# Two mixture-of-experts layers over 32 positions, with gated residuals

A Trainium2 kernel in raw Bass, and a series of changes to it. Each change is traced through the code, then its result is given.

The 32 positions are worked in eight blocks of 512 columns (`BW`), first through layer zero (five mixed and three proprio blocks, 70 pairs of hidden chunks) and then through layer one (six pairs a block: two shared, four routed). The tensor engine multiplies in three terms from high and low halves of weights and activations, into PSUM tensors `z`, `y` and `m`. The scalar engine applies the activations into `h` and makes high halves `hhi`, the vector engine forms `hlo`, applies gates and closes blocks, the pool engine adds weighted parts and finishes the gates, and the sync queue moves data. Counting semaphores order the engines: `z_ready` counts first-layer chunks, `h_ready`, `split_done` and `mm2_done` count pairs. Layer-one gates are turned into `gT`, written to DRAM and spread back into two alternating wide buffers, one per block parity.

## The inputs

The reference program's inputs, by name, type and shape:

~~~text
x: float32 [128, 32, 128]
cond_1024: float32 [128, 128]
L0_cond_gate_w: float32 [384, 4]
L0_cond_gate_b: float32 [4]
L0_cond_time_w: float32 [128, 8]
L0_cond_time_b: float32 [8]
L0_cond_ew1: float32 [4, 128, 512]
L0_cond_eb1: float32 [4, 512]
L0_cond_ew2: float32 [4, 512, 128]
L0_cond_eb2: float32 [4, 128]
L0_cond_sw1: float32 [128, 512]
L0_cond_sb1: float32 [512]
L0_cond_sw2: float32 [512, 128]
L0_cond_sb2: float32 [128]
L1_cond_router_W: float32 [256, 8]
L1_cond_router_bias: float32 [8]
L1_cond_w1: float32 [128, 256]
L1_cond_w3: float32 [128, 256]
L1_cond_w2: float32 [256, 128]
L1_cond_W1e: float32 [8, 128, 128]
L1_cond_W2e: float32 [8, 128, 128]
~~~

## The kernel

This version passes the check below. Parts that the changes do not touch are left out, as marked.

~~~python
from contextlib import ExitStack
import concourse.bass as bass
from concourse import mybir
ALU = mybir.AluOpType
ACT = mybir.ActivationFunctionType
AX = mybir.AxisListType.X
F32 = mybir.dt.float32
F32R = mybir.dt.float32r
BF16 = mybir.dt.bfloat16
P = 128
L = 32
LH = L // 3
LP = L - 2 * LH
E0, H0 = 4, 512
C0 = H0 // P
SH = E0
E1, HS1 = 8, 256
C1 = HS1 // P
TB = 4
BW = TB * P
HW = BW // 2
NB = L // TB
NBM = 2 * LH // TB
NBP = NB - NBM
BIG = 3.0e38
WHOLE = {e: [(e, 0, BW)] for e in (0, 1, 2, 3, SH)}
BOTH = [(1, 0, HW), (2, HW, BW)]
JOBS = {"mixed": [WHOLE[SH], WHOLE[0], WHOLE[3], BOTH],
        "proprio": [WHOLE[SH], WHOLE[0], WHOLE[1], WHOLE[2], WHOLE[3]]}
L0_PAIRS = 2 * (NBM * 4 + NBP * 5)
RUN = 2 * TB
RUNS = L // RUN
LATE_TURN = 3
PEELED = LATE_TURN + 1
EARLY = L - RUN
# ... lines 36 to 42 left out
W_ORDER = ((SH, 1), (0, 1), (SH, 2), (0, 2), (3, 0), (1, 0), (2, 0))
W_COLUMNS = {0: slice(0, 2 * H0), 1: slice(0, H0), 2: slice(H0, 2 * H0)}
class Block:
    def __init__(self, kind, start, step=0, first=False, of_parity=None):
        self.kind, self.first, self.parity = kind, first, start % 2
        self.of_parity = start // 2 if of_parity is None else of_parity
# ... lines 49 to 65 left out
    def shifted(self, by):
        at = self.at + by * BW
        return slice(at, at + BW) if isinstance(self.at, int) else bass.ds(at, BW)
def l0_last_adds(kind):
    return len(JOBS[kind]) - 1
def build(nc, x, cond, gate_w, gate_b, time_w, time_b, ew1, eb1, ew2, eb2, sw1, sb1, sw2, sb2,
          router_W, router_bias, w1, w3, w2, W1e, W2e, out):
    ctx = ExitStack()
    with ctx:
        def sb(name, shape, dt=F32):
            return ctx.enter_context(nc.sbuf_tensor("sb_" + name, shape, dt))
        def sem(name):
            return ctx.enter_context(nc.semaphore(name))
        z = ctx.enter_context(nc.psum_tensor("ps_z", [P, 4, BW], F32))
        y = ctx.enter_context(nc.psum_tensor("ps_y", [P, 2, BW], F32))
        m = ctx.enter_context(nc.psum_tensor("ps_m", [P, 2, BW], F32))
# ... lines 82 to 100 left out
        vrow = sb("vrow", [1, 20])
        gw = sb("gw", [P, 3, E0])
        tw = sb("tw", [P, 2 * E0])
        rw = sb("rw", [P, 2, E1])
        rsplit = sb("rsplit", [P, 2, E1], F32R)
        cnat = sb("cnat", [P, P])
        csig = sb("csig", [P, 2, P])
        silu = sb("silu", [P, P])
        cT = sb("cT", [P, 2, P])
        sums = sb("sums", [P, 5, P])
        warm = sb("warm", [P, 2])
        agg = sb("agg", [P, 3, P])
        aggT = sb("aggT", [P, 3, P])
        rows = sb("rows", [P, 24])
        g0 = sb("g0", [P, 8, E0])
        g0s = sb("g0s", [P, 6])
        wbe = sb("wbe", [P, E0])
        wT = sb("wT", [E0, P])
        wdiag = sb("wdiag", [E0, E0, P])
        wmask = sb("wmask", [E0, 3, P])
        wb = sb("wb", [P, E0, P])
        base = sb("base", [P, 3, P])
        g1 = sb("g1", [P, 5, L, E1])
        g1s = sb("g1s", [P, 5, L])
        gates = sb("gates", [P, NB, E1, TB])
        gT = sb("gT", [RUN * E1, RUNS, P])
        raw_flat = raw[:, :, :].rearrange("p e n -> p (e n)")
        wide_gates = [xnat[:, :, :].rearrange("p l d -> p (l d)"), raw_flat[:, 0:E1 * BW]]
        x2T = raw_flat[:, E1 * BW:(E1 + 1) * BW]
        ostage = raw_flat[:, (E1 + 1) * BW:(E1 + 2) * BW].rearrange("p (t d) -> p t d", t=TB)
        gates_row = nc.dram_tensor("gates_row", [NB, E1 * BW], F32, kind="Internal").ap()
        x_in, rows_in, gates_in = sem("x_in"), sem("rows_in"), sem("gates_in")
        xnat_in = [sem(f"xnat_in{k}") for k in range(3)]
        c_in, b_in = sem("c_in"), sem("b_in")
        w_in = [[sem(f"w{k}_in{e}") for k in (1, 2)] for e in range(E0 + 1)]
        v_in = sem("v_in")
        consts, warm_ready = sem("consts"), sem("warm_ready")
        x_turned = sem("x_turned")
        xhi_done, xT_done = sem("xhi_done"), sem("xT_done")
        x_ready = sem("x_ready")
# ... lines 141 to 177 left out
        def hw(tensor):
            return tensor[:, 0:2 * LH, :].rearrange("p (s l) d -> p s l d", s=2)
        def part_of(b, j):
            return x2T if b.first and j == 1 else part[:, j % 2, :]
        @block.sync
        def _(sp):
            def mixed(tensor, at):
                return hw(tensor)[:, :, bass.ds(at, TB // 2), :]
            def weights(e, layer):
                src = (sw1, sw2)[layer - 1] if e == SH else (ew1, ew2)[layer - 1][e]
                if layer == 2:
                    src = src.rearrange("(c h) d -> h c d", c=C0)
                sp.dma_start(raw[:, e, W_COLUMNS[layer]], src).then_inc(w_in[e][layer - 1], 16)
# ... lines 191 to 207 left out
            staged = xstage[:, :, :].rearrange("p (s l) d -> p s l d", s=2)
            sp.dma_start(staged, mixed(x, TB)).then_inc(x_in, 16)
            sp.wait_ge(w_ready, len(W_ORDER))
            for at, n, src in ((O_W1, HS1, w1), (O_W3, HS1, w3),
                               (O_W2, C1 * P, w2.rearrange("(c h) d -> h c d", c=C1)),
                               (O_W1E, E1 * P, W1e.rearrange("e c h -> c e h")),
                               (O_W2E, E1 * P, W2e.rearrange("e h d -> h e d"))):
                sp.dma_start(raw1[:, at:at + n], src).then_inc(v_in, 16)
            with sp.Fori(0, NBM - 3) as r:
                sp.wait_ge(x_turned, r + 3)
                sp.dma_start(staged, mixed(x, r * 2 + 6)).then_inc(x_in, 16)
            with sp.Fori(0, NBP) as r:
                sp.wait_ge(x_turned, r + NBM)
                sp.dma_start(xstage[:, :, :], x[:, bass.ds(r * TB + 2 * LH, TB), :]).then_inc(x_in, 16)
            def write_gates(k0, k1, number):
                sp.wait_ge(gT_ready, number)
                rows = gates_row.rearrange("b (r s) -> (b r) s", s=P).rearrange("(k r) s -> r k s", k=RUNS)
                sp.dma_start(rows[:, k0:k1, :], gT[:, k0:k1, :]).then_inc(row_written, 16)
                sp.wait_ge(row_written, 16 * number)
            def spread_gates(n):
                row = gates_row[n:n + 1, :].to_broadcast([P, E1 * BW])
                sp.dma_start(wide_gates[n % 2], row).then_inc(wide_in[n % 2], 16)
            def store(n):
                sp.wait_ge(bank_read, n + 1)
                for half, at in ((0, n * 2), (2, n * 2 + LH)) if n < NBM else ((0, n * TB), (2, n * TB + 2)):
                    sp.dma_start(out[:, at:at + 2, :], ostage[:, half:half + 2, :]).then_inc(stored, 16)
# ... lines 234 to 246 left out
        def _(pool):
# ... lines 248 to 254 left out
            def diagonal(tile):
                return pool.affine_select(out=tile[:, :], in_=tile[:, :], compare_op=ALU.not_equal, fill=1.0,
                                          base=0, pattern=[[-1, P]], channel_multiplier=1)
# ... lines 258 to 264 left out
            def x_lo(b, columns, number):
                pool.wait_ge(xhi_done, number)
                pool.tensor_tensor(xlo[:, columns], xT[:, columns], xhi[:, columns].bitcast(F32),
                                   ALU.subtract).then_inc(x_ready, 1)
            def w_lo(n):
                e, columns = W_ORDER[n][0], W_COLUMNS[W_ORDER[n][1]]
                pool.wait_ge(w_hi_done, n + 1)
                pool.tensor_tensor(wlo[:, e, columns], raw[:, e, columns], whi[:, e, columns].bitcast(F32),
                                   ALU.subtract).then_inc(w_ready, 1)
            def v_lo(n):
                at, end = L1_PIECES[n]
                pool.wait_ge(v_hi_done, n + 1)
                pool.tensor_tensor(vlo[:, at:end], raw1[:, at:end], vhi[:, at:end].bitcast(F32),
                                   ALU.subtract).then_inc(v_ready, 1)
            def add_base(b):
                pool.wait_ge(y_used, b.index + 1)
# ... lines 281 to 286 left out
                else:
                    other = base[:, 2, :].unsqueeze(1).to_broadcast([P, TB, P])
                    own = acc[:, :].rearrange("p (b c) -> p b c", b=TB)
                pool.tensor_tensor(own, own, other, ALU.add).then_inc(base_added, 1)
            def add_part(b, j):
                pool.wait_ge(part_ready, b.adds + j)
                if b.first:
                    pool.wait_ge(*((y_used, 1) if j == 1 else (adds_done, 1) if j == 2 else (base_added, 1)))
                elif j == 1:
                    pool.wait_ge(base_added, b.index + 1)
# ... lines 297 to 299 left out
            def weight_part(b, j):
                pool.wait_ge(part_ready, j)
                pool.wait_ge(wb_ready, 1)
                own = part_of(b, j).rearrange("p (b c) -> p b c", b=TB)
                weights = wb[:, JOBS[b.kind][j][0][0], :].unsqueeze(1).to_broadcast([P, TB, P])
                pool.tensor_tensor(own, own, weights, ALU.mult).then_inc(part_weighted, 1)
                pool.wait_ge(part_weighted, j)
            def l0_block(b, next_x, hooks=None):
                if b.first:
                    x_lo(b, b.shifted(1), 2)
                    for j in (1, 2):
                        weight_part(b, j)
                        add_part(b, j)
                    add_base(b)
                    add_part(b, 3)
                    return
                for j in range(len(JOBS[b.kind])):
                    if j == 0:
                        add_base(b)
                    else:
                        add_part(b, j)
                    if j == 1 and next_x:
                        x_lo(b, b.shifted(1), b.index + 2)
                    if hooks:
                        hooks(j)
            steps = [0]
            def link(ins):
                steps[0] += 1
                ins.then_inc(pool_step, 1)
                pool.wait_ge(pool_step, steps[0])
            def finish_gates(n0, n1, number):
                at, shape = slice(n0 * TB, n1 * TB), [P, (n1 - n0) * TB, E1]
                work, chosen, low = (g1[:, k, at, :] for k in (2, 3, 4))
                inverse, half = (g1s[:, k, at].unsqueeze(2).to_broadcast(shape) for k in (2, 4))
                pool.wait_ge(gates_scaled, number)
                link(pool.tensor_tensor(work, work, inverse, ALU.mult))
                link(pool.tensor_tensor(low, chosen, half, ALU.mult))
                pool.tensor_tensor(gates[:, n0:n1, :, :].rearrange("p b e t -> p b t e"),
                                   work.rearrange("p (b t) e -> p b t e", t=TB),
                                   low.rearrange("p (b t) e -> p b t e", t=TB), ALU.add).then_inc(gates_ready, 1)
            for n in range(len(W_ORDER)):
                w_lo(n)
            l0_block(Block("mixed", 0, first=True), True)
            with pool.Fori(0, NBM - 1) as r:
                l0_block(Block("mixed", 1, r), True)
            l0_block(Block("proprio", NBM), True)
            l0_block(Block("proprio", NBM + 1), True, lambda j: v_lo(j - 1) if 1 <= j <= 3 else None)
            l0_block(Block("proprio", NB - 1), False, lambda j: finish_gates(0, EARLY // TB, 1) if j == 2 else None)
            finish_gates(EARLY // TB, NB, 2)
        @block.scalar
        def _(act):
            def x_hi(columns, number):
                act.wait_ge(xT_done, number)
                act.activation(xhi[:, columns], xT[:, columns], ACT.Copy).then_inc(xhi_done, 1)
            def w_hi(n):
                e, layer = W_ORDER[n]
                for k in (1, 2) if layer == 0 else (layer,):
                    act.wait_ge(w_in[e][k - 1], 16)
                columns = W_COLUMNS[layer]
                act.activation(whi[:, e, columns], raw[:, e, columns], ACT.Copy).then_inc(w_hi_done, 1)
            def hidden_l0(b, p):
                buf = p % 2
                for j in range(2):
                    c = 2 * (p % 2) + j
                    act.wait_ge(z_ready, b.pairs * 2 + (2 * p + j + 1))
                    if j == 0 and not (b.first and p < 2):
                        act.wait_ge(split_done, b.pairs + (p - 1))
                    for e, lo, hi in JOBS[b.kind][p // 2]:
                        last = act.activation(h[:, buf, j, lo:hi], z[:, 2 * buf + j, lo:hi],
                                              ACT.Gelu_apprx_tanh, bias=bT[:, C0 * e + c:C0 * e + c + 1])
                last.then_inc(h_ready, 1)
                if p % 2 == 0:
                    act.wait_ge(h_ready, b.pairs + (p + 1))
                    if not (b.first and p < 2):
                        act.wait_ge(mm2_done, b.pairs + (p - 1))
                    act.activation(hhi[:, buf, :, :], h[:, buf, :, :], ACT.Copy).then_inc(hi_act, 1)
            def l0_block(b, next_x, hooks=None):
                for p in range(2 * len(JOBS[b.kind])):
                    hidden_l0(b, p)
                    if p == 4 and next_x:
                        x_hi(b.shifted(1), b.index + 2)
                    if hooks:
                        hooks(p)
# ... lines 383 to 389 left out
            def sixth_hooks(p):
                if p < 3:
                    at, end = L1_PIECES[p]
                    act.wait_ge(v_in, 16 * 5)
                    act.activation(vhi[:, at:end], raw1[:, at:end], ACT.Copy).then_inc(v_hi_done, 1)
                if p == 4:
                    exp_router(0, EARLY, 1)
            def last_hooks(p):
                if p == 9:
                    act.activation(warm[:, 1:2], warm[:, 0:1], ACT.Gelu)
                    turned_gates(0, RUNS - 1, 1)
            def exp_router(t0, t1, number):
                act.wait_ge(logits1_ready, number)
                act.activation(g1[:, 1, t0:t1, :], g1[:, 0, t0:t1, :], ACT.Exp, scale=-1.0).then_inc(exp1, 1)
            def gated_hi(b, p, before):
                for j in range(2):
                    n = b.chunks + (2 * (p - 2) + j + 1 - (E1 if before else 0))
                    act.wait_ge(gated, n)
                    if j == 0:
                        act.wait_ge(mm2_done, b.pairs + (p - 1 - (L1_PAIRS if before else 0)))
                    act.activation(hhi[:, p % 2, j, :], h[:, p % 2, j, :], ACT.Copy).then_inc(ghi_done, 1)
            def copy_out(number):
                act.wait_ge(out_turned, number)
                if not (isinstance(number, int) and number == 1):
                    act.wait_ge(stored, (number - 1) * 32)
                act.activation(ostage, y[:, 1, :].rearrange("p (t d) -> p t d", t=TB),
                               ACT.Copy).then_inc(bank_read, 1)
            def shared_chunk_hi(b, p):
                act.wait_ge(swiglu, b.shared + (p + 1))
                act.wait_ge(mm2_done, b.pairs + (p - 1))
                act.activation(hhi[:, p, 0, :], h[:, p, 0, :], ACT.Copy).then_inc(shared_hi, 1)
            def l1_block(b, hooks=None):
                for p in range(L1_PAIRS):
                    buf = p % 2
                    if p == 0 and not b.first:
                        gated_hi(b, L1_PAIRS - 1, True)
                    if p > 2:
                        gated_hi(b, p - 1, False)
                    act.wait_ge(split_done, b.pairs + (p - 1))
                    if p < C1:
                        act.wait_ge(z_ready, b.pairs * 2 + (2 * p + 1))
                        act.activation(h[:, buf, 0, :], z[:, 2 * buf, :], ACT.Tanh, scale=0.5).then_inc(h_ready, 1)
                    else:
                        act.wait_ge(z_ready, b.pairs * 2 + (2 * p + 2))
                        act.activation(h[:, buf, :, :], z[:, 2 * buf:2 * buf + 2, :], ACT.Gelu).then_inc(h_ready, 1)
                    if p == 1:
                        shared_chunk_hi(b, 0)
                        shared_chunk_hi(b, 1)
                    if p == 3 and not b.first:
                        copy_out(b.index)
                    if hooks:
                        hooks(p)
            def turned_gates(k0, k1, number):
                act.wait_ge(g_turned, number)
                src = m[0:RUN * E1, 0, 0:(k1 - k0) * P].rearrange("p (k s) -> p k s", s=P)
                act.activation(gT[:, k0:k1, :], src, ACT.Copy).then_inc(gT_ready, 1)
            act.wait_ge(warm_ready, 1)
            act.activation(warm[:, 1:2], warm[:, 0:1], ACT.Gelu_apprx_tanh)
            act.wait_ge(c_in, 16)
            act.activation(csig[:, 0, :], cnat[:, :], ACT.Tanh, scale=0.5).then_inc(c_tanh, 1)
            w_hi(0)
            x_hi(slice(0, BW), 1)
# ... lines 452 to 458 left out
            l0_block(Block("proprio", NBM + 1), True, sixth_hooks)
            l0_block(Block("proprio", NB - 1), False, last_hooks)
            def early_hooks(k):
                def hooks(p):
                    if p == L1_PAIRS - 1 and k == LATE_TURN:
                        turned_gates(RUNS - 1, RUNS, 2)
                    if k == 1 and p == 5:
                        exp_router(EARLY, L, 2)
                return hooks
            for k in range(PEELED):
                l1_block(Block("l1", k, first=k == 0), early_hooks(k))
            with act.Fori(0, NB - PEELED) as r:
                l1_block(Block("l1", PEELED, r))
            gated_hi(Block("l1", NB), L1_PAIRS - 1, True)
            copy_out(NB)
        @block.tensor
        def _(pe):
            def three(dst, hi, lo, rhs_hi, rhs_lo, start, stop, **kw):
                pe.matmul(dst, hi, rhs_hi, start=start, stop=False, **kw)
                pe.matmul(dst, lo, rhs_hi, start=False, stop=False, **kw)
                return pe.matmul(dst, hi, rhs_lo, start=False, stop=stop, **kw)
            def turn_x(number, positions=None):
                if positions is None:
                    pe.wait_ge(wb_ready, 2)
                    pe.wait_ge(x_in, number * 16 - 32)
                    pe.wait_ge(xT_done, number - 1)
                for t in range(TB):
                    src = xstage[:, t, :] if positions is None else xnat[:, positions[t], :]
                    last = pe.transpose(m[:, 0, t * P:(t + 1) * P], src, ident[:, :])
                last.then_inc(x_turned, 1)
            def first_layer_l0(b, p, by=0):
                buf = p % 2
                if not (b.first and p < 2 and not by):
                    pe.wait_ge(h_ready, b.pairs + (p - 1))
                if p == 0:
                    pe.wait_ge(x_ready, b.index + 1)
                for j in range(2):
                    c = 2 * (p % 2) + j
                    for e, lo, hi in JOBS[b.kind][p // 2]:
                        cols = bass.ds(b.at + lo, hi - lo)
                        last = three(z[:, 2 * buf + j, lo:hi], whi[:, e, c * P:(c + 1) * P],
                                     wlo[:, e, c * P:(c + 1) * P], xhi[:, cols], xlo[:, cols], True, True)
                    last.then_inc(z_ready, 1)
            def second_layer_l0(b, p):
                n_jobs = len(JOBS[b.kind])
                j0, buf = p // 2, p % 2
                bank = (n_jobs - 1 - j0) % 2
                pe.wait_ge(split_done, b.pairs + (p + 1))
                if p % 2 == 0:
                    if j0 == 2:
# ... lines 509 to 514 left out
                for j in range(2):
                    c = 2 * (p % 2) + j
                    for n, (e, lo, hi) in enumerate(segments):
                        at = H0 + c * P
                        last = three(y[:, bank, lo:hi], whi[:, e, at:at + P], wlo[:, e, at:at + P],
                                     hhi[:, buf, j, lo:hi], hlo[:, buf, j, lo:hi],
                                     c == 0 and n == 0, c == C0 - 1, skip_group_check=len(segments) > 1)
                last.then_inc(mm2_done, 1)
            def l0_block(b, following, next_x, hooks=None):
                n = 2 * len(JOBS[b.kind])
                for p in range(n):
                    if b.first and p % 2 == 0 and p + 2 < n:
                        pe.wait_ge(w_ready, {0: 2, 2: 5, 4: 7}[p])
                    if p + 2 < n:
                        first_layer_l0(b, p + 2)
                    else:
                        following(p + 2 - n)
                    if b.first and p in (0, 2):
                        pe.wait_ge(w_ready, 3 if p == 0 else 4)
                    second_layer_l0(b, p)
                    if p == 1 and b.first:
                        pe.wait_ge(xT_done, 1)
                        turn_x(2, (2, 3, LH + 2, LH + 3))
                    elif p == 1 and next_x:
                        turn_x(b.index + 2)
                    if hooks:
                        hooks(p)
            def turn_cond():
                pe.wait_ge(silu_ready, 1)
                pe.transpose(m[:, 1, 0:P], silu[:, :], ident[:, :])
                pe.transpose(m[:, 1, P:2 * P], cnat[:, :], ident[:, :]).then_inc(c_turned, 1)
# ... lines 546 to 552 left out
            def gate_means():
                pe.wait_ge(rows_ready, 1)
                pe.wait_ge(agg_ready, 2)
                for j in range(3):
                    last = pe.transpose(m[:, 1, j * P:(j + 1) * P], agg[:, j, :], ident[:, :])
                last.then_inc(agg_turned, 1)
            def gate_logits():
                pe.wait_ge(gates_in, 16 * 2)
                pe.wait_ge(aggT_ready, 2)
                for j in range(3):
                    pe.matmul(m[:, 1, 408:412], aggT[:, j, :], gw[:, j, :], start=j == 0, stop=False)
                pe.matmul(m[:, 1, 408:412], ones[0:1, :], vrow[:, 0:4], start=False, stop=True).then_inc(logits0, 1)
            def first_hooks(p):
                if p == 0:
# ... lines 567 to 581 left out
            def route(block, dst, first):
                pe.wait_ge(x1_ready, 2 * (block + 1))
                for t in range(block * TB, (block + 1) * TB):
                    at = slice(t * P, (t + 1) * P)
                    to = (t - first) * 2 * E1
                    pe.matmul(dst[:, to:to + 2 * E1], xhi[:, at], rsplit[:, :, :].rearrange("p k e -> p (k e)"),
                              start=True, stop=False, skip_group_check=True)
                    last = pe.matmul(dst[:, to:to + E1], xlo[:, at], rsplit[:, 0, :],
                                     start=False, stop=True, skip_group_check=True)
                return last
            def turn_gates(k0, k1, number):
                pe.wait_ge(gates_ready, number)
                for k in range(k0, k1):
                    last = pe.transpose(m[0:RUN * E1, 0, (k - k0) * P:(k - k0 + 1) * P],
                                        gates[:, 2 * k:2 * k + 2, :, :].rearrange("p b e t -> p (b e t)"), ident[:, :])
                last.then_inc(g_turned, 1)
            def fifth_hooks(p):
                if p == 2:
                    pe.wait_ge(r_ready, 2)
                if 2 <= p < 2 + NBM:
                    route(p - 2, m[:, 1, :], 0)
            def sixth_hooks(p):
                if p == 2:
                    route(NBM, m[:, 1, :], 0).then_inc(logits1, 1)
            def last_hooks(p):
                if p == 8:
                    pe.wait_ge(xT_done, NB)
                    turn_gates(0, RUNS - 1, 1)
            def first_layer_l1(b, p):
                buf = p % 2
                if p in (2, 3):
                    pe.wait_ge(swiglu, b.shared + (p - 1))
                else:
                    pe.wait_ge(h_ready, b.pairs + (p - 1))
                if b.first and p in (0, 2):
                    pe.wait_ge(v_ready, 1 if p == 0 else 2)
                if p < 2:
                    offsets = (O_W1 + p * P, O_W3 + p * P)
                else:
                    offsets = tuple(O_W1E + (2 * (p - 2) + j) * P for j in range(2))
                for j, at in enumerate(offsets):
                    three(z[:, 2 * buf + j, :], vhi[:, at:at + P], vlo[:, at:at + P],
                          xhi[:, b.columns], xlo[:, b.columns], True, True).then_inc(z_ready, 1)
            def second_layer_l1(b, p):
                buf = p % 2
                if p == 2 and b.first:
                    pe.wait_ge(v_ready, 3)
                if p == 0 and b.first:
                    pe.wait_ge(part_ready, L0_PARTS)
                elif p == 0:
                    pe.wait_ge(y_used, b.index + NB)
                pe.wait_ge(split_done, b.pairs + (p + 1))
                if p < 2:
                    at = O_W2 + p * P
                    last = three(y[:, 0, :], vhi[:, at:at + P], vlo[:, at:at + P],
                                 hhi[:, buf, 0, :], hlo[:, buf, 0, :], p == 0, False)
                else:
                    for j in range(2):
                        at = O_W2E + (2 * (p - 2) + j) * P
                        last = three(y[:, 0, :], vhi[:, at:at + P], vlo[:, at:at + P],
                                     hhi[:, buf, j, :], hlo[:, buf, j, :], False, p == L1_PAIRS - 1 and j == 1)
                last.then_inc(mm2_done, 1)
            def turn_out(number):
                pe.wait_ge(y_used, number + NB)
                if not (isinstance(number, int) and number == 1):
                    pe.wait_ge(bank_read, number - 1)
                for t in range(TB):
                    last = pe.transpose(y[:, 1, t * P:(t + 1) * P], x2T[:, t * P:(t + 1) * P], ident[:, :])
                last.then_inc(out_turned, 1)
            def l1_block(b, following=None, hooks=None):
                for p in range(L1_PAIRS):
                    if p + 2 < L1_PAIRS:
                        first_layer_l1(b, p + 2)
                    elif following:
                        following(p + 2 - L1_PAIRS)
                    if p == 1:
                        second_layer_l1(b, 0)
                    if p > 0:
                        second_layer_l1(b, p)
                    if p == 1 and not b.first:
                        turn_out(b.index)
                    if hooks:
                        hooks(p)
            def keep_busy(n):
                for _ in range(n):
                    pe.matmul(z[:, 3, 0:P], ident[:, :], ident[:, :], start=True, stop=True)
            b = Block("mixed", 0, first=True)
            pe.wait_ge(consts, 5 + E1)
# ... lines 670 to 687 left out
            def early_hooks(k):
                def hooks(p):
                    if k == 0 and p == 5:
                        route(NB - 2, m[:, 1, :], EARLY)
                        route(NB - 1, m[:, 1, :], EARLY).then_inc(logits1, 1)
                    if k == LATE_TURN and p == 3:
                        turn_gates(RUNS - 1, RUNS, 2)
                return hooks
# ... lines 696 to 703 left out
        def _(dve):
            steps = [0]
            def link(ins):
                steps[0] += 1
                ins.then_inc(dve_step, 1)
                dve.wait_ge(dve_step, steps[0])
            def tt(out_, a, b_, op):
                return dve.tensor_tensor(out_, a, b_, op)
            def x_copy(columns, number):
                dve.wait_ge(x_turned, number)
                dve.tensor_copy(xT[:, columns], m[:, 0, :]).then_inc(xT_done, 1)
            def split_l0(b, p):
# ... lines 716 to 718 left out
                else:
                    dve.wait_ge(h_ready, b.pairs + (p + 1))
                    if not (b.first and p < 2):
                        dve.wait_ge(mm2_done, b.pairs + (p - 1))
                    dve.tensor_copy(hhi[:, buf, :, :], h[:, buf, :, :]).then_inc(hi_dve, 1)
                    dve.wait_ge(hi_dve, b.halves + (p // 2 + 1))
                tt(hlo[:, buf, :, :], h[:, buf, :, :], hhi[:, buf, :, :].bitcast(F32),
                   ALU.subtract).then_inc(split_done, 1)
            def job_out(b, j, columns):
                n_jobs = len(JOBS[b.kind])
                bank = (n_jobs - 1 - j) % 2
                dve.wait_ge(mm2_done, b.pairs + (2 * j + 2))
                if j == 0:
                    if not b.first:
                        dve.wait_ge(x1_ready, b.index * 2)
                    tt(acc[:, :], y[:, bank, :], xT[:, columns], ALU.add).then_inc(y_used, 1)
                    return
                if b.first and j < 3:
# ... lines 737 to 747 left out
                else:
# ... lines 749 to 751 left out
                    dst = part[:, j % 2, :].rearrange("p (b c) -> p b c", b=TB)
                tt(dst, src, weights, ALU.mult).then_inc(part_ready, 1)
            def close_l0(b, steps=(0, 1)):
                if 0 in steps:
# ... lines 756 to 763 left out
            def l0_block(b, before, next_x, hooks=None):
                n_jobs = len(JOBS[b.kind])
                for p in range(2 * n_jobs):
                    split_l0(b, p)
                    if p == 3 and next_x:
                        x_copy(b.shifted(1), b.index + 2)
                    if before is not None and p == 0:
                        job_out(before, len(JOBS[before.kind]) - 1, before.columns)
                    if before is not None and p == 1:
                        close_l0(before)
                    if hooks:
                        hooks(p)
                    if p >= 2 and p % 2 == 0:
                        job_out(b, p // 2 - 1, b.columns)
# ... lines 778 to 782 left out
            def positions_sum(k):
                dve.wait_ge(xnat_in[k], 16)
                if k < 2:
                    src = hw(xnat)[:, :, 0:TB, :] if k == 0 else hw(xnat)[:, :, TB:, :]
                    link(dve.tensor_reduce(sums[:, 2 * k:2 * k + 2, :], src.rearrange("p s l d -> p s d l"), AX, ALU.add))
                else:
                    link(dve.tensor_reduce(sums[:, 4, :], xnat[:, 2 * LH:, :].rearrange("p l d -> p d l"), AX, ALU.add))
# ... lines 790 to 814 left out
            def gate_weights(step):
# ... lines 816 to 822 left out
                if step == 1:
# ... lines 824 to 828 left out
                    link(dve.reciprocal(g0s[:, 4:5], g0s[:, 5:6]))
                    dve.tensor_scalar(wbe[:, :], g0[:, 5, :], g0s[:, 4:5], None, ALU.mult).then_inc(wbe_ready, 1)
            def spread_l0():
                dve.wait_ge(w_turned, 1)
# ... lines 833 to 840 left out
                dve.tensor_scalar(base[:, :, :], m[:, 0, 0:3 * P].rearrange("p (k b) -> p k b", k=3),
                                  bT[:, 20:21], None, ALU.add).then_inc(wb_ready, 1)
            def first_hooks(p):
                if p == 0:
# ... lines 845 to 856 left out
                if p == 6:
                    dve.tensor_copy(rsplit[:, 0, :], rw[:, 0, :]).then_inc(r_ready, 1)
                    dve.wait_ge(r_ready, 1)
                    tt(rsplit[:, 1, :], rw[:, 0, :], rsplit[:, 0, :].bitcast(F32), ALU.subtract).then_inc(r_ready, 1)
                if p == 7:
                    spread_l0()
            def logits_l1(t0, t1, number):
# ... lines 864 to 867 left out
                link(tt(work, parts[:, :, 0, :], rows[:, 8:16].unsqueeze(1).to_broadcast([P, t, E1]), ALU.add))
                tt(value, work, parts[:, :, 1, :], ALU.add).then_inc(logits1_ready, 1)
            def choose_l1(step, t0, t1, number):
                t = t1 - t0
                value, score, work, chosen, second = (g1[:, k, t0:t1, :] for k in range(5))
                best, denom, inverse, over, half = (g1s[:, k, t0:t1] for k in range(5))
                def wide(v):
                    return v.unsqueeze(2).to_broadcast([P, t, E1])
                found = chosen if step < 4 else second
                if step == 0:
                    dve.wait_ge(exp1, number)
                    link(dve.tensor_scalar(work, score, 1.0, None, ALU.add))
                    link(dve.reciprocal(score, work))
                if step == 1:
                    link(tt(value, score, rows[:, 16:24].unsqueeze(1).to_broadcast([P, t, E1]), ALU.add))
                if step == 4:
                    link(dve.scalar_tensor_tensor(out=value, in0=chosen, scalar=-BIG, in1=value,
                                                  op0=ALU.mult, op1=ALU.add))
                if step in (1, 4):
                    link(dve.tensor_reduce(best, value, AX, ALU.max))
                if step in (2, 5):
                    link(tt(work, value, wide(best), ALU.is_equal))
                    link(tt(work, work, order[:, :].unsqueeze(1).to_broadcast([P, t, E1]), ALU.mult))
                if step in (3, 6):
                    link(dve.tensor_reduce(best, work, AX, ALU.max))
                    link(tt(found, work, wide(best), ALU.is_equal))
                if step == 7:
                    link(tt(chosen, chosen, second, ALU.add))
                    link(tt(work, chosen, score, ALU.mult))
                if step == 8:
                    link(dve.tensor_reduce(denom, work, AX, ALU.add))
                    link(dve.tensor_scalar(over, denom, 1e-9, None, ALU.is_gt))
                    link(dve.tensor_scalar(half, denom, 1e-9, None, ALU.add))
                if step == 9:
                    link(dve.reciprocal(inverse, half))
                    link(tt(inverse, inverse, over, ALU.mult))
                    dve.tensor_scalar(half, over, -0.5, 0.5, ALU.mult, ALU.add).then_inc(gates_scaled, 1)
            def sixth_hooks(p):
                if p == 3:
                    logits_l1(0, EARLY, 1)
                if p >= 5:
                    choose_l1(p - 5, 0, EARLY, 1)
            def last_hooks(p):
                if p < 5:
                    choose_l1(p + 5, 0, EARLY, 1)
            def gate_routed(b, p, between=None):
                buf = p % 2
                if p == 2:
                    dve.wait_ge(wide_in[b.parity], b.of_parity * 16 + 16)
                dve.wait_ge(h_ready, b.pairs + (p + 1))
                for j in range(2):
                    e = 2 * (p - 2) + j
                    tt(h[:, buf, j, :], h[:, buf, j, :], wide_gates[b.parity][:, e * BW:(e + 1) * BW],
                       ALU.mult).then_inc(gated, 1)
                if between:
                    between(p)
                for j in range(2):
                    dve.wait_ge(ghi_done, b.chunks + (2 * (p - 2) + j + 1))
                    last = tt(hlo[:, buf, j, :], h[:, buf, j, :], hhi[:, buf, j, :].bitcast(F32), ALU.subtract)
                last.then_inc(split_done, 1)
            def gate_shared(b):
                for p in range(C1):
                    dve.wait_ge(h_ready, b.pairs + (p + 1))
                    dve.wait_ge(z_ready, b.pairs * 2 + (2 * p + 2))
                    dve.scalar_tensor_tensor(out=h[:, p, 1, :], in0=h[:, p, 0, :], scalar=1.0, in1=z[:, 2 * p, :],
                                             op0=ALU.add, op1=ALU.mult).then_inc(half_gated, 1)
                    dve.wait_ge(half_gated, b.shared + (p + 1))
                    dve.scalar_tensor_tensor(out=h[:, p, 0, :], in0=h[:, p, 1, :], scalar=0.5,
                                             in1=z[:, 2 * p + 1, :], op0=ALU.mult, op1=ALU.mult).then_inc(swiglu, 1)
                if not b.first:
                    close_l1(b.pairs, b.index, b.shifted(-1))
                for p in range(C1):
                    dve.wait_ge(shared_hi, b.shared + (p + 1))
                    tt(hlo[:, p, 0, :], h[:, p, 0, :], hhi[:, p, 0, :].bitcast(F32),
                       ALU.subtract).then_inc(split_done, 1)
            def close_l1(pairs, number, columns):
                dve.wait_ge(mm2_done, pairs)
                if not (isinstance(number, int) and number == 1):
                    dve.wait_ge(bank_read, number - 1)
                dve.scalar_tensor_tensor(out=x2T, in0=y[:, 0, :], scalar=1.0 / 3.0, in1=xT[:, columns],
                                         op0=ALU.mult, op1=ALU.add).then_inc(y_used, 1)
            def l1_block(b, between=None):
                gate_shared(b)
                if between:
                    between(0)
                for p in range(C1, L1_PAIRS):
                    gate_routed(b, p, between)
# ... lines 955 to 962 left out
            def second_l1(p):
                if p == 0:
                    logits_l1(EARLY, L, 2)
            def choose_last(p, of):
                for step in {(2, 2): (0, 1), (2, 3): (2, 3), (2, 4): (4, 5), (2, 5): (6, 7), (3, 2): (8, 9)}.get((of, p), ()):
                    choose_l1(step, EARLY, L, 2)
# ... lines 969 to 971 left out
            dve.wait_ge(c_turned, 1)
            dve.tensor_copy(cT[:, :, :], m[:, 1, 0:2 * P].rearrange("p (a d) -> p a d", a=2)).then_inc(c_ready, 1)
            dve.wait_ge(xT_done, 1)
            dve.wait_ge(xhi_done, 1)
            tt(xlo[:, 0:BW], xT[:, 0:BW], xhi[:, 0:BW].bitcast(F32), ALU.subtract).then_inc(x_ready, 1)
            dve.wait_ge(bT_turned, 1)
            dve.tensor_copy(bT[:, :], y[:, 0, 0:21]).then_inc(bT_ready, 1)
            positions_sum(1)
            l0_block(Block("mixed", 0, first=True), None, True, first_hooks)
            with dve.Fori(0, NBM - 1) as r:
                l0_block(Block("mixed", 1, r), Block("mixed", 0, r), True)
            l0_block(Block("proprio", NBM), Block("mixed", NBM - 1), True)
            l0_block(Block("proprio", NBM + 1), Block("proprio", NBM), True, sixth_hooks)
            l0_block(Block("proprio", NB - 1), Block("proprio", NB - 2), False, last_hooks)
            l1_block(Block("l1", 0, first=True), first_l1)
            l1_block(Block("l1", 1), second_l1)
            l1_block(Block("l1", 2), lambda p: choose_last(p, 2))
            l1_block(Block("l1", 3), lambda p: choose_last(p, 3))
            with dve.Fori(0, (NB - 4) // 2) as r:
                l1_block(Block("l1", 4, r * 2, of_parity=r + 2))
                l1_block(Block("l1", 5, r * 2, of_parity=r + 2))
            close_l1(L0_PAIRS + L1_PAIRS * NB, NB, slice((NB - 1) * BW, NB * BW))
_L0 = ["gate_w", "gate_b", "time_w", "time_b", "ew1", "eb1", "ew2", "eb2", "sw1", "sb1", "sw2", "sb2"]
_L1 = ["router_W", "router_bias", "w1", "w3", "w2", "W1e", "W2e"]
_INS = ["x", "cond_1024"] + ["L0_cond_" + n for n in _L0] + ["L1_cond_" + n for n in _L1]
_OUTS = [((P, L, P), "float32")]
def kernel(**inputs):
    import numpy as _np
    import concourse.bacc as _bacc
    from concourse import mybir as _mybir
# ... lines 1002 to 1004 left out
    for name in _INS:
        a = _np.ascontiguousarray(inputs[name])
        arrays[f"in_{name}_dram"] = a
        args.append(nc.dram_tensor(f"in_{name}_dram", a.shape, _mybir.dt.from_np(a.dtype), kind="ExternalInput").ap())
    for i, (shape, dtype) in enumerate(_OUTS):
        dt = _mybir.dt.from_np(_np.dtype(dtype))
        args.append(nc.dram_tensor(f"out_{i}_dram", shape, dt, kind="ExternalOutput").ap())
# ... lines 1012 to 1015 left out
~~~

## The check

Each version is built for the chip and then run in the instruction-level simulator with its race detector on. The run must end, and the outputs must be finite and agree with the reference within bounds. A version can fail by a data race (a PSUM bank conflict among them), a semaphore race, a deadlock, NaN or inf, wrong values, a read of memory that it has not written, or a refusal by the build. The simulator fills memory that was never written with NaN and refuses most reads of bytes that still belong to an earlier tile.

## Change 1, to the kernel above

~~~diff
--- before.py
+++ after.py
@@ -604,7 +604,7 @@
                 if p == 2:
                     route(NBM, m[:, 1, :], 0).then_inc(logits1, 1)
             def last_hooks(p):
-                if p == 8:
+                if p == 5:
                     pe.wait_ge(xT_done, NB)
                     turn_gates(0, RUNS - 1, 1)
             def first_layer_l1(b, p):
@@ -622,8 +622,20 @@
                 for j, at in enumerate(offsets):
                     three(z[:, 2 * buf + j, :], vhi[:, at:at + P], vlo[:, at:at + P],
                           xhi[:, b.columns], xlo[:, b.columns], True, True).then_inc(z_ready, 1)
-            def second_layer_l1(b, p):
+            def second_layer_l1(b, p, last_block=False):
                 buf = p % 2
+                if last_block and p >= L1_PAIRS - 2:
+                    at = [O_W2E + (2 * (p - 2) + j) * P for j in range(2)]
+                    for j in range(2):
+                        pe.wait_ge(ghi_done, b.chunks + (2 * (p - 2) + j + 1))
+                        for weights in (vhi, vlo):
+                            pe.matmul(y[:, 0, :], weights[:, at[j]:at[j] + P], hhi[:, buf, j, :], start=False, stop=False)
+                    pe.wait_ge(split_done, b.pairs + (p + 1))
+                    for j in range(2):
+                        last = pe.matmul(y[:, 0, :], vhi[:, at[j]:at[j] + P], hlo[:, buf, j, :],
+                                         start=False, stop=p == L1_PAIRS - 1 and j == 1)
+                    last.then_inc(mm2_done, 1)
+                    return
                 if p == 2 and b.first:
                     pe.wait_ge(v_ready, 3)
                 if p == 0 and b.first:
~~~

The change issues `turn_gates` after pair 5 instead of pair 8 in the tensor engine's `last_hooks`, and adds a `last_block` path to `second_layer_l1`, off by default. Two things are to be checked: whether `gates_ready` reaches 1 without needing any tensor-engine work queued behind that wait, and whether `mm2_done` still counts one increment per pair with the same operands ready for every call of `second_layer_l1`.

On the pool engine `finish_gates(0, EARLY // TB, 1)` runs after `add_part(b, 2)` of the last block, which needs job 2's part. The vector engine makes that part in `job_out` at its pair 6, on `mm2_done` of `b.pairs + 6`, and posts `gates_scaled` earlier, at pair 4. The tensor engine issues `second_layer_l0(b, 5)`, the sixth of those increments, before `hooks(5)`. The vector split of pair 6 needs the scalar engine's pair 6, whose `z` was issued at tensor iteration 4. The scalar engine meets `g_turned` only at pair 9. Everything behind `gates_ready` 1 therefore stands ahead of the wait, and `pe.wait_ge(xT_done, NB)` still frees `m` bank 0.

The new parameter is `last_block=False`. The calls in `l1_block`, `second_layer_l1(b, 0)` and `second_layer_l1(b, p)`, pass nothing for it, so the added branch is never entered. A block makes six calls, pairs 0 to 5. Each keeps `pe.wait_ge(split_done, b.pairs + (p + 1))` and ends in one `last.then_inc(mm2_done, 1)`, so counts and operands are unchanged.

Verdict: it passes the check.

Result: the version passed the check.

## Change 2, to the kernel above

~~~diff
--- before.py
+++ after.py
@@ -988,8 +988,8 @@
             l1_block(Block("l1", 2), lambda p: choose_last(p, 2))
             l1_block(Block("l1", 3), lambda p: choose_last(p, 3))
             with dve.Fori(0, (NB - 4) // 2) as r:
-                l1_block(Block("l1", 4, r * 2, of_parity=r + 2))
-                l1_block(Block("l1", 5, r * 2, of_parity=r + 2))
+                l1_block(Block("l1", 4, r * 2))
+                l1_block(Block("l1", 5, r * 2))
             close_l1(L0_PAIRS + L1_PAIRS * NB, NB, slice((NB - 1) * BW, NB * BW))
 _L0 = ["gate_w", "gate_b", "time_w", "time_b", "ew1", "eb1", "ew2", "eb2", "sw1", "sb1", "sw2", "sb2"]
 _L1 = ["router_W", "router_bias", "w1", "w3", "w2", "W1e", "W2e"]
~~~

The change drops the explicit `of_parity=r + 2` from the two blocks in the vector engine's final loop, so `Block` derives that field from `start`. Two things are to be checked: whether the `wide_in` wait in `gate_routed` asks on every pass for the transfer that fills the current block's gates, and whether `wide_gates[b.parity]` holds that block's row throughout its four pairs' multiplies.

`Block` sets `self.of_parity = start // 2 if of_parity is None else of_parity`; the step has no part in it. `dve.Fori(0, (NB - 4) // 2)` makes two passes, serving blocks 4 and 5, then 6 and 7. Starts 4 and 5 both give 2, on both passes. `spread_gates(n)` adds 16 to `wide_in[n % 2]`, so rows 0, 2, 4 and 6 bring the even semaphore to 16, 32, 48 and 64. `gate_routed` asks for `b.of_parity * 16 + 16`, which is 48. That is right for block 4 and one transfer short for block 6.

For block 6 `start % 2` selects `wide_gates[0]`, the bytes of `xnat`. Row 4 has already supplied 48, so the wait passes at once. The remaining wait before the multiply, `h_ready`, counts scalar-engine activations and says nothing about a DMA. The first multiply of pair 2 reads 512 columns of `xnat` unordered against row 6's write: a data race, and on a chip block 4's gates could be applied. Block 7 has the same shortfall, but comes later in the pass.

Verdict: it fails with a data race.

Result: the version failed with a data race.

~~~text
RaceCondition: Single-core race (core 0)
READ(sb_xnat) without proper synchronization with prior op WRITE(sb_xnat) that updates wide_in_even to 64, but this READ only waited on wide_in_even >= 48. The prior op is SDMA packets on HWDGE queue of SP (qSPDynamicHW) engines 0,1,2,3,4,5,6,7,8,9,10,11,12,13,14,15 (#47 on engine 0).
Prior Instruction I-147 :  SP DMACopy wait:S[row_written]>=32 out=[dt.float32@sb_xnat_set:[[4096, 128], [1, 4096]]] in=[dt.float32@gates_row_set+24576:[[0, 128], [1, 4096]]] queue=qSPDynamicHW mode=Copy oob_is_err=True cce_op=AluOpType.bypass single_packet=False ant_dge_precooked=True  update:S[wide_in_even]+=16
[cut]
~~~

## Change 3, on top of change 1

~~~diff
--- before.py
+++ after.py
@@ -107,10 +107,10 @@
         csig = sb("csig", [P, 2, P])
         silu = sb("silu", [P, P])
         cT = sb("cT", [P, 2, P])
-        sums = sb("sums", [P, 5, P])
+        gate_space = sb("gate_space", [P, 11, P])
+        sums = gate_space[:, 0:5, :]
+        agg, aggT = gate_space[:, 5:8, :], gate_space[:, 8:11, :]
         warm = sb("warm", [P, 2])
-        agg = sb("agg", [P, 3, P])
-        aggT = sb("aggT", [P, 3, P])
         rows = sb("rows", [P, 24])
         g0 = sb("g0", [P, 8, E0])
         g0s = sb("g0s", [P, 6])
@@ -128,6 +128,8 @@
         wide_gates = [xnat[:, :, :].rearrange("p l d -> p (l d)"), raw_flat[:, 0:E1 * BW]]
         x2T = raw_flat[:, E1 * BW:(E1 + 1) * BW]
         ostage = raw_flat[:, (E1 + 1) * BW:(E1 + 2) * BW].rearrange("p (t d) -> p t d", t=TB)
+        third = gate_space[:, :, :].rearrange("p n s -> p (n s)")[:, 0:2 * BW].rearrange("p (j n) -> p j n", j=2)
+        h1 = [h[:, 0, :, :], h[:, 1, :, :], third]
         gates_row = nc.dram_tensor("gates_row", [NB, E1 * BW], F32, kind="Internal").ap()
         x_in, rows_in, gates_in = sem("x_in"), sem("rows_in"), sem("gates_in")
         xnat_in = [sem(f"xnat_in{k}") for k in range(3)]
@@ -344,7 +346,7 @@
                 l0_block(Block("mixed", 1, r), True)
             l0_block(Block("proprio", NBM), True)
             l0_block(Block("proprio", NBM + 1), True, lambda j: v_lo(j - 1) if 1 <= j <= 3 else None)
-            l0_block(Block("proprio", NB - 1), False, lambda j: finish_gates(0, EARLY // TB, 1) if j == 2 else None)
+            l0_block(Block("proprio", NB - 1), False, lambda j: finish_gates(0, EARLY // TB, 1) if j == 1 else None)
             finish_gates(EARLY // TB, NB, 2)
         @block.scalar
         def _(act):
@@ -407,7 +409,7 @@
                     act.wait_ge(gated, n)
                     if j == 0:
                         act.wait_ge(mm2_done, b.pairs + (p - 1 - (L1_PAIRS if before else 0)))
-                    act.activation(hhi[:, p % 2, j, :], h[:, p % 2, j, :], ACT.Copy).then_inc(ghi_done, 1)
+                    act.activation(hhi[:, p % 2, j, :], h1[p % 3][:, j, :], ACT.Copy).then_inc(ghi_done, 1)
             def copy_out(number):
                 act.wait_ge(out_turned, number)
                 if not (isinstance(number, int) and number == 1):
@@ -421,17 +423,17 @@
             def l1_block(b, hooks=None):
                 for p in range(L1_PAIRS):
                     buf = p % 2
+                    act.wait_ge(split_done, b.pairs + (p - (1 if b.first and p < 2 else 2)))
+                    if p < C1:
+                        act.wait_ge(z_ready, b.pairs * 2 + (2 * p + 1))
+                        act.activation(h1[p][:, 0, :], z[:, 2 * buf, :], ACT.Tanh, scale=0.5).then_inc(h_ready, 1)
+                    else:
+                        act.wait_ge(z_ready, b.pairs * 2 + (2 * p + 2))
+                        act.activation(h1[p % 3], z[:, 2 * buf:2 * buf + 2, :], ACT.Gelu).then_inc(h_ready, 1)
                     if p == 0 and not b.first:
                         gated_hi(b, L1_PAIRS - 1, True)
                     if p > 2:
                         gated_hi(b, p - 1, False)
-                    act.wait_ge(split_done, b.pairs + (p - 1))
-                    if p < C1:
-                        act.wait_ge(z_ready, b.pairs * 2 + (2 * p + 1))
-                        act.activation(h[:, buf, 0, :], z[:, 2 * buf, :], ACT.Tanh, scale=0.5).then_inc(h_ready, 1)
-                    else:
-                        act.wait_ge(z_ready, b.pairs * 2 + (2 * p + 2))
-                        act.activation(h[:, buf, :, :], z[:, 2 * buf:2 * buf + 2, :], ACT.Gelu).then_inc(h_ready, 1)
                     if p == 1:
                         shared_chunk_hi(b, 0)
                         shared_chunk_hi(b, 1)
@@ -669,7 +671,7 @@
                     if p == 1:
                         second_layer_l1(b, 0)
                     if p > 0:
-                        second_layer_l1(b, p)
+                        second_layer_l1(b, p, last_block=following is None)
                     if p == 1 and not b.first:
                         turn_out(b.index)
                     if hooks:
@@ -923,19 +925,19 @@
                 if p < 5:
                     choose_l1(p + 5, 0, EARLY, 1)
             def gate_routed(b, p, between=None):
-                buf = p % 2
+                buf, own = p % 2, h1[p % 3]
                 if p == 2:
                     dve.wait_ge(wide_in[b.parity], b.of_parity * 16 + 16)
                 dve.wait_ge(h_ready, b.pairs + (p + 1))
                 for j in range(2):
                     e = 2 * (p - 2) + j
-                    tt(h[:, buf, j, :], h[:, buf, j, :], wide_gates[b.parity][:, e * BW:(e + 1) * BW],
+                    tt(own[:, j, :], own[:, j, :], wide_gates[b.parity][:, e * BW:(e + 1) * BW],
                        ALU.mult).then_inc(gated, 1)
                 if between:
                     between(p)
                 for j in range(2):
                     dve.wait_ge(ghi_done, b.chunks + (2 * (p - 2) + j + 1))
-                    last = tt(hlo[:, buf, j, :], h[:, buf, j, :], hhi[:, buf, j, :].bitcast(F32), ALU.subtract)
+                    last = tt(hlo[:, buf, j, :], own[:, j, :], hhi[:, buf, j, :].bitcast(F32), ALU.subtract)
                 last.then_inc(split_done, 1)
             def gate_shared(b):
                 for p in range(C1):
@@ -990,8 +992,9 @@
             dve.tensor_copy(bT[:, :], y[:, 0, 0:21]).then_inc(bT_ready, 1)
             positions_sum(1)
             l0_block(Block("mixed", 0, first=True), None, True, first_hooks)
-            with dve.Fori(0, NBM - 1) as r:
-                l0_block(Block("mixed", 1, r), Block("mixed", 0, r), True)
+            l0_block(Block("mixed", 1), Block("mixed", 0, first=True), True)
+            with dve.Fori(0, NBM - 2) as r:
+                l0_block(Block("mixed", 2, r), Block("mixed", 1, r), True)
             l0_block(Block("proprio", NBM), Block("mixed", NBM - 1), True)
             l0_block(Block("proprio", NBM + 1), Block("proprio", NBM), True, sixth_hooks)
             l0_block(Block("proprio", NB - 1), Block("proprio", NB - 2), False, last_hooks)
~~~

The change rotates layer-one hidden tiles over three buffers, the third carved from `gate_space`, moves activations ahead of `gated_hi`, uses the `last_block` path, finishes early gates sooner and peels a vector block. Two things are to be checked: whether each relaxed `split_done` wait covers every earlier read of the `h1` buffer being overwritten, and whether `sums` and `agg` are dead before `third` is first written.

`h1[p % 3]` gives pairs 0 to 5 the buffers 0, 1, 2, 0, 1, 2, so a tile overwrites that of pair p - 3, across blocks too. `split_done` gains one per pair, and `b.pairs + (p - 2)` covers pairs through p - 3. That subtract is the vector engine's last read of the tile and follows the scalar copy into `hhi`, through `ghi_done` or `shared_hi`. The copy stands no later than scalar iteration p - 2, so the wait closes no circle. In the first block `b.pairs` is 70; pairs 0 and 1 wait for 69 and 70, the last layer-zero tiles in buffers 0 and 1.

`third` takes columns 0 to 1023 of `gate_space`: `sums` (640) and `agg` (384), but not `aggT`. Both are inputs of the layer-zero gates, which `spread_l0` spreads in block 0, and `turn_x` holds the tensor engine for `wb_ready` 2. The first write to `third` is layer-one pair 2, behind `z_ready` 146. Matmuls complete in program order (the Trainium skill, TensorE page), so `gate_means` had long read `agg`. The `last_block` path waits for each chunk's `ghi_done` before its `hhi` matmuls and for `split_done` before the `hlo` ones, and still posts one `mm2_done`. The earlier `finish_gates` is met, as `gates_scaled` 1 is posted at vector pair 4 ahead of the part that `add_part(b, 1)` needs. The peeled block 1 and three passes from 2 still make blocks 1 to 4.

Verdict: it passes the check.

Result: the version passed the check.

## Change 4, on top of change 3

~~~diff
--- before.py
+++ after.py
@@ -399,6 +399,7 @@
             def last_hooks(p):
                 if p == 9:
                     act.activation(warm[:, 1:2], warm[:, 0:1], ACT.Gelu)
+                if p == 6:
                     turned_gates(0, RUNS - 1, 1)
             def exp_router(t0, t1, number):
                 act.wait_ge(logits1_ready, number)
~~~

The change moves the scalar engine's `turned_gates(0, RUNS - 1, 1)` in the last layer-zero block from after pair 9 to after pair 6, leaving the `Gelu` warm-up at 9. Two things are to be checked: whether `g_turned` reaches 1 without any scalar-engine work queued behind that wait, and whether the copy into `gT` reads `m` bank 0 after its transposes and before its next writer.

The tensor engine posts `g_turned` from `turn_gates(0, RUNS - 1, 1)`, after its pair 5. Reaching that point takes splits of pairs 0 to 5, hence scalar pairs 0 to 5. `gates_ready` 1 comes from `finish_gates` at `j == 1`, which needs job 1's part and `gates_scaled`. The vector engine produces both at its pair 4, from scalar pairs up to 4 and `mm2_done` of `b.pairs + 4`. The scalar engine has issued pairs 0 to 6 before its hook at 6. Pair 6 itself waits for `z` issued at tensor iteration 4, five splits and five second layers. Nothing behind the wait is needed, so it is met.

`last.then_inc(g_turned, 1)` sits on the third of three transposes, which complete in issue order, so the copy into `gT[:, 0:3, :]` reads finished data. The next writer of `m` bank 0 is `turn_gates(RUNS - 1, RUNS, 2)` in layer-one block 3 at p = 3. Earlier in that iteration, `first_layer_l1(b, 5)` waits for `h_ready` 70 + 18 + 4 = 92, posted by the scalar engine's strict FIFO queue after this copy. The bank is free.

Verdict: it passes the check.

Result: the version passed the check.

## Change 5, on top of change 3

~~~diff
--- before.py
+++ after.py
@@ -399,6 +399,7 @@
             def last_hooks(p):
                 if p == 9:
                     act.activation(warm[:, 1:2], warm[:, 0:1], ACT.Gelu)
+                if p == 6:
                     turned_gates(0, RUNS - 1, 1)
             def exp_router(t0, t1, number):
                 act.wait_ge(logits1_ready, number)
@@ -937,7 +938,7 @@
                     between(p)
                 for j in range(2):
                     dve.wait_ge(ghi_done, b.chunks + (2 * (p - 2) + j + 1))
-                    last = tt(hlo[:, buf, j, :], own[:, j, :], hhi[:, buf, j, :].bitcast(F32), ALU.subtract)
+                    last = tt(hlo[:, buf, j, :], h[:, buf, j, :], hhi[:, buf, j, :].bitcast(F32), ALU.subtract)
                 last.then_inc(split_done, 1)
             def gate_shared(b):
                 for p in range(C1):
@@ -992,9 +993,8 @@
             dve.tensor_copy(bT[:, :], y[:, 0, 0:21]).then_inc(bT_ready, 1)
             positions_sum(1)
             l0_block(Block("mixed", 0, first=True), None, True, first_hooks)
-            l0_block(Block("mixed", 1), Block("mixed", 0, first=True), True)
-            with dve.Fori(0, NBM - 2) as r:
-                l0_block(Block("mixed", 2, r), Block("mixed", 1, r), True)
+            with dve.Fori(0, NBM - 1) as r:
+                l0_block(Block("mixed", 1, r), Block("mixed", 0, r), True)
             l0_block(Block("proprio", NBM), Block("mixed", NBM - 1), True)
             l0_block(Block("proprio", NBM + 1), Block("proprio", NBM), True, sixth_hooks)
             l0_block(Block("proprio", NB - 1), Block("proprio", NB - 2), False, last_hooks)
~~~

The change moves the scalar engine's `turned_gates` to pair 6, takes the minuend of `hlo` in `gate_routed` from `h[:, buf, j, :]`, and returns the peeled vector block to its loop. Two things are to be checked: whether the `g_turned` wait is reachable at pair 6, and whether the tile from which `hhi` is subtracted is the one that `gated_hi` copied, for every routed pair.

The tensor engine turns the early gates after its pair 5, which takes scalar pairs 0 to 5. `gates_ready` 1 needs job 1's part and `gates_scaled`, both made at vector pair 4. All of that scalar work precedes the hook at pair 6, so the `g_turned` wait is reachable. The restored loop of four passes still covers blocks 1 to 4.

In `gate_routed`, `buf` is `p % 2` while `own` is `h1[p % 3]`. For pairs 2, 3, 4 and 5 the minuend is now `h[:, 0]`, `h[:, 1]`, `h[:, 0]`, `h[:, 1]`, while `gated_hi` copied `third`, `h[:, 0]`, `h[:, 1]`, `third`. No pair matches, so `hlo` is wrong for every routed pair, though only the final comparison would show that. A race is met earlier. Block 0's pair 4 now reads `h[:, 0, 0, :]` in its subtract. The scalar engine's `Tanh` of block 1, pair 0, overwrites those bytes after `split_done` 76 - 2 = 74, which covers pairs 0 to 3 only. Its `z` matmuls are issued by `following(0)` ahead of `second_layer_l1(b, 4)`, so they add no later split. Read and write on `h` are unordered.

Verdict: it fails with a data race.

Result: the version failed with a data race.

~~~text
RaceCondition: Single-core race (core 0)
WRITE(sb_h) without proper synchronization with prior op READ(sb_h) which is DVE instruction #254, but this WRITE is only synchronized with DVE instructions through #252.
Prior Instruction I-3064 : DVE TensorTensor wait:S[ghi_done]>=5 out=[dt.float32r@sb_hlo_set:[[2048, 128], [1, 512]]] in=[dt.float32@sb_h_set:[[2048, 128], [1, 512]], dt.float32@sb_hhi_set:[[2048, 128], [1, 512]]] op=AluOpType.subtract 
Current Instruction I-800 : ACT Activation wait:S[z_ready]>=153 out=[dt.float32@sb_h_set:[[2048, 128], [1, 512]]] in=[dt.float32@ps_z_set:[[2048, 128], [1, 512]], 0, 0.5, 0] func=ActivationFunctionType.Tanh  update:S[h_ready]++1
~~~
